# Masked attention with residual, then per-token channel convolution with bias

A Trainium2 kernel in raw Bass, and a series of changes to it. Each change is traced through the code, then its result is given.

`build_attention` projects each pair of heads, splits the result into high and low F32R parts, and forms scores with the row maximum subtracted and the mask offset added through the extra rows 64 to 66 of `keys2` and `quer2`. The scalar engine takes exponentials, Pool sums them for the denominators, the vector engine makes the low parts and maxima, and the tensor engine does every matmul into `sc`, `pv` and two shared `misc` banks. Each engine runs a first batch, a loop over the middle batches and a last batch; semaphores with computed counts order buffers and banks, and `USES` numbers each bank's uses. `build_conv` then reads `x1`, multiplies three bf16 parts by Toeplitz matrices built from `cond`, adds the bias and stores `out`.

## The inputs

The reference program's inputs, by name, type and shape:

~~~text
x: float32 [16, 512, 1024]
cond_2048: float32 [16, 1024]
L0_cond_Wq: float32 [512, 512]
L0_cond_Wo: float32 [512, 512]
L1_cond_b: float32 [1024]
~~~

## The kernel

This version passes the check below.

~~~python
import numpy as np
import concourse.bass as bass
from concourse import mybir
from contextlib import ExitStack
F32 = mybir.dt.float32
F32R = mybir.dt.float32r
BF16 = mybir.dt.bfloat16
ACT = mybir.ActivationFunctionType
ALU = mybir.AluOpType
AX = mybir.AxisListType
B, D, T = 16, 512, 1024
NH, DK = 8, 64
P = 128
HALF = 512
PAIRS = NH // 2
DT = D // P
KT = T // P
SCALE = DK ** -0.5
BIG = 1e30
BAND = 96
NP32, NPHI, NPLO = 4, 4, 2
LAG = 2
MAX_AT = {1: [0], 2: [1], 3: [2, 3], 4: [4], 5: [5, 6], 6: [7]}
VT_AT = {3: 0, 5: 1}
PROJ_AT = {2: 0, 4: 1}
OUT_AT = {(0, 1, 0): 0, (0, 1, 2): 1, (0, 1, 4): 2, (0, 1, 6): 3,
          (1, 0, 0): 4, (1, 0, 1): 5, (1, 0, 6): 6, (1, 0, 7): 7}
def misc_items(p, i, t, first_pair, out_prev, has_next_pair, has_next_head):
    items = []
    if i == 0 and t == 3 and not first_pair:
        items += [("den", 0), ("den", 1)]
    if has_next_head:
        for q in MAX_AT.get(t, []):
            items += [("max", q, 0), ("max", q, 1)]
        if t in VT_AT:
            items.append(("vt", VT_AT[t]))
    if i == 0 and t in PROJ_AT and has_next_pair:
        items.append(("proj", PROJ_AT[t]))
    if out_prev and (p, i, t) in OUT_AT:
        items.append(("out", OUT_AT[(p, i, t)]))
    if has_next_head and t == 7:
        items.append(("mt",))
    return items
def batch_items(first, last):
    steps = {}
    for p in range(PAIRS):
        for i in range(2):
            for t in range(KT):
                end = last and p == PAIRS - 1
                steps[(p, i, t)] = misc_items(p, i, t, first and p == 0, not first, not end, not (end and i == 1))
    return steps
HEAD_START = [("max", q, h) for q in range(KT) for h in range(2)] + [("vt", 0), ("vt", 1), ("mt",)]
PHASES = {
    "start": {"pair": [("proj", 0), ("proj", 1)], "head": HEAD_START},
    "first": batch_items(True, False),
    "mid": batch_items(False, False),
    "last": batch_items(False, True),
    "end": {"den": [("den", 0), ("den", 1)], "out": [("out", o) for o in range(2 * DT)]},
}
PER_BATCH = sum(len(x) for x in PHASES["mid"].values())
assert PER_BATCH % 2 == 0
def bank_uses():
    at, n = {}, 0
    for phase, steps in PHASES.items():
        for step, items in steps.items():
            for item in items:
                at[(phase, step, item)] = n
                n += 1
        if phase == "mid":
            n += PER_BATCH * (B - 3)
    return at
USES = bank_uses()
def build_attention(nc, x, cond, wqT, woT, x1):
    with ExitStack() as ctx:
        def sb(name, shape, dt):
            return ctx.enter_context(nc.sbuf_tensor(name, shape, dt))
        def ps(name, shape):
            return ctx.enter_context(nc.psum_tensor(name, shape, F32))
        def sem(name):
            return ctx.enter_context(nc.semaphore(name))
        wq = sb("wq", [P, DT, D], F32)
        wo = sb("wo", [P, PAIRS, D], F32)
        ident = sb("ident", [P, P], F32)
        ident_r = sb("ident_r", [P, P], F32R)
        pick = sb("pick", [P, 2, P], F32)
        xb = sb("xb", [P, DT, T], F32)
        mask = sb("mask", [P, T], F32)
        mask8 = sb("mask8", [KT, P], F32)
        off8 = sb("off8", [KT, P], F32R)
        hi = sb("hi", [P, T], F32R)
        lo = sb("lo", [P, T], F32R)
        mhi = sb("mhi", [P, T], F32R)
        mlo = sb("mlo", [P, T], F32R)
        keys = sb("keys", [P, 2, T], F32R)
        quer = sb("quer", [P, 2, T], F32R)
        keys2 = sb("keys2", [BAND, 2, T], F32R)
        quer2 = sb("quer2", [BAND, 2, T], F32R)
        val = sb("val", [P, 2, KT, P], F32R)
        mx = sb("mx", [P, 2 * KT], F32)
        mrow = sb("mrow", [P, KT], F32)
        mneg = sb("mneg", [KT, P], F32)
        mparts = sb("mparts", [KT, 3, P], F32R)
        p32 = sb("p32", [P, NP32, T], F32)
        phi = sb("phi", [P, NPHI, T], F32R)
        plo = sb("plo", [P, NPLO, T], F32R)
        psumk = sb("psumk", [P, 4, T], F32)
        ca = sb("ca", [P, T], F32)
        cb = sb("cb", [P, T], F32)
        rden = sb("rden", [P, T], F32)
        cnorm = sb("cnorm", [P, T], F32)
        ct = sb("ct", [P, PAIRS, T], F32)
        xo = sb("xo", [P, 2, T], F32)
        sc = ps("sc", [P, 2, T])
        pv = ps("pv", [P, T])
        misc = ps("misc", [P, 2, HALF])
        s_const = sem("s_const")
        s_ident = sem("s_ident")
        s_x = sem("s_x")
        s_mask8 = sem("s_mask8")
        s_off8 = sem("s_off8")
        bank_full = [sem("bank_full0"), sem("bank_full1")]
        bank_free = [sem("bank_free0"), sem("bank_free1")]
        s_hi = sem("s_hi")
        s_lo = sem("s_lo")
        s_masked = sem("s_masked")
        s_ops = [sem("s_ops0"), sem("s_ops1")]
        s_rows = [sem("s_rows0"), sem("s_rows1")]
        s_zero = sem("s_zero")
        s_val = sem("s_val")
        s_mx = sem("s_mx")
        s_mrow = sem("s_mrow")
        s_mneg = sem("s_mneg")
        s_mphi = sem("s_mphi")
        s_mparts = sem("s_mparts")
        s_sc = sem("s_sc")
        s_p32 = sem("s_p32")
        s_phi = sem("s_phi")
        s_plo = sem("s_plo")
        s_sum = sem("s_sum")
        s_pv = sem("s_pv")
        s_cab = sem("s_cab")
        s_rden = sem("s_rden")
        s_cadd = sem("s_cadd")
        s_cnorm = sem("s_cnorm")
        s_ct = sem("s_ct")
        s_xo_in = [sem("s_xo_in0"), sem("s_xo_in1")]
        s_xo = sem("s_xo")
        s_xo_out = [sem("s_xo_out0"), sem("s_xo_out1")]
        def head(b, p, i):
            return b * NH + 2 * p + i
        def pair(b, p):
            return b * PAIRS + p
        def bank(phase, b, step, item):
            n = USES[(phase, step, item)]
            if phase == "mid":
                return n % 2, n // 2 + (b - 1) * (PER_BATCH // 2)
            return n % 2, n // 2
        def following(b, p, i):
            if i == 0:
                return b, p, 1
            return (b, p + 1, 0) if p < PAIRS - 1 else (b + 1, 0, 0)
        def next_pair(b, p):
            return (b, p + 1) if p < PAIRS - 1 else (b + 1, 0)
        def before(b, p):
            return (b, p - 1) if p > 0 else (b - 1, PAIRS - 1)
        def run(eng, start, batch, end):
            start()
            batch("first", 0)
            with eng.Fori(1, B - 1) as b:
                batch("mid", b)
            batch("last", B - 1)
            end()
        def half(h):
            return slice(h * HALF, (h + 1) * HALF)
        def tok(t):
            return slice(t * P, (t + 1) * P)
        x_v = x.rearrange("b (k p) t -> b p k t", p=P)
        cond_v = cond.rearrange("b (o t) -> b o t", o=1)
        block = ctx.enter_context(nc.Block())
        @block.sync
        def _(sp):
            def load_x(b, staged):
                if staged is not None:
                    sp.wait_ge(s_masked, staged)
                sp.dma_start(xb[:], x_v[b]).then_inc(s_x, 16)
                sp.dma_start(mask[:], cond_v[b].to_broadcast([P, T])).then_inc(s_x, 16)
            def load_mask8(b, used):
                if used is not None:
                    sp.wait_ge(s_mparts, used)
                sp.dma_start(mask8[:], cond[b].rearrange("(k n) -> k n", n=P)).then_inc(s_mask8, 16)
            def operands(b, p, i, free):
                if free is not None:
                    sp.wait_ge(s_sc, free)
                sp.wait_ge(s_masked, 2 * pair(b, p) + 2)
                src = slice(DK * i, DK * i + DK)
                for dst, part in ((keys[0:DK, i, :], hi), (keys[DK:P, i, :], lo), (quer[0:DK, i, :], mhi),
                                  (quer[DK:P, i, :], mhi), (keys2[0:DK, i, :], hi), (quer2[0:DK, i, :], mlo)):
                    sp.dma_start(dst.bitcast(F32), part[src, :].bitcast(F32)).then_inc(s_ops[i], 16)
            def rows(b, p, i):
                sp.wait_ge(s_mparts, head(b, p, i) + 1)
                for r in range(3):
                    sp.dma_start(quer2[DK + r:DK + r + 1, i, :].bitcast(F32),
                                 mparts[:, r, :].bitcast(F32)).then_inc(s_rows[i], 16)
                sp.dma_start(keys2[DK + 2:DK + 3, i, :].bitcast(F32), off8[:].bitcast(F32)).then_inc(s_rows[i], 16)
            def context(b, p):
                sp.wait_ge(s_cnorm, pair(b, p) + 1)
                sp.dma_start(ct[:, p, :], cnorm[:]).then_inc(s_ct, 16)
            def load_xo(b, m, wait):
                if wait:
                    sp.wait_ge(s_xo_out[m % 2], b * 32 + 16 * (m // 2))
                sp.dma_start(xo[:, m % 2, :], x_v[b][:, m, :]).then_inc(s_xo_in[m % 2], 16)
            def store_xo(b, m):
                sp.wait_ge(s_xo, b * 2 * DT + 2 * m + 2)
                sp.dma_start(x1[b].rearrange("(k p) t -> k p t", p=P)[m], xo[:, m % 2, :]).then_inc(s_xo_out[m % 2], 16)
            def start():
                sp.dma_start(wq[:], wqT.rearrange("(k p) e -> p k e", p=P)).then_inc(s_const, 16)
                load_x(0, None)
                load_mask8(0, None)
                sp.dma_start(wo[:], woT.rearrange("(k p) e -> p k e", p=P)).then_inc(s_const, 16)
                operands(0, 0, 0, None)
                sp.wait_ge(s_zero, 3)
                rows(0, 0, 0)
            def batch(phase, b):
                for p in range(PAIRS):
                    for i in range(2):
                        end = phase == "last" and p == PAIRS - 1
                        nb, np_, ni = following(b, p, i)
                        if not (end and i == 1):
                            first = phase == "first" and p == 0 and i == 0
                            operands(nb, np_, ni, None if first else head(b, p, i) * KT)
                        if i == 1 and p > 0:
                            context(b, p - 1)
                        if phase != "first" and (p, i) == (0, 0):
                            load_xo(b - 1, 0, True)
                            load_xo(b - 1, 1, True)
                            context(b - 1, PAIRS - 1)
                        if phase != "first" and (p, i) == (0, 1):
                            store_xo(b - 1, 0)
                            store_xo(b - 1, 1)
                        if phase != "last" and (p, i) == (2, 1):
                            load_x(b + 1, 2 * pair(b, 3) + 2)
                        if not (end and i == 1):
                            rows(nb, np_, ni)
                        if phase != "first" and (p, i) == (0, 1):
                            load_xo(b - 1, 2, True)
                            load_xo(b - 1, 3, True)
                        if phase != "first" and (p, i) == (1, 0):
                            store_xo(b - 1, 2)
                            store_xo(b - 1, 3)
                        if phase != "last" and (p, i) == (3, 0):
                            load_mask8(b + 1, head(b, 3, 1) + 1)
            def end():
                load_xo(B - 1, 0, True)
                load_xo(B - 1, 1, True)
                context(B - 1, PAIRS - 1)
                store_xo(B - 1, 0)
                load_xo(B - 1, 2, True)
                store_xo(B - 1, 1)
                load_xo(B - 1, 3, True)
                store_xo(B - 1, 2)
                store_xo(B - 1, 3)
                for s in s_xo_out:
                    sp.wait_ge(s, 32 * B)
            run(sp, start, batch, end)
        @block.tensor
        def _(pe):
            def take(phase, b, step, item):
                k, n = bank(phase, b, step, item)
                if not isinstance(n, int) or n > 0:
                    pe.wait_ge(bank_free[k], n)
                return misc[:, k, :], bank_full[k]
            def project(phase, b, p, step, h):
                out, full = take(phase, b, step, ("proj", h))
                nb, np_ = (b, p) if phase == "start" else next_pair(b, p)
                if h == 0 and np_ == 0:
                    pe.wait_ge(s_x, 32 * nb + 32)
                for k in range(DT):
                    last = pe.matmul(out, wq[:, k, np_ * P:(np_ + 1) * P], xb[:, k, half(h)],
                                     start=(k == 0), stop=(k == DT - 1))
                last.then_inc(full, 1)
            def ops_ready(b, p, i):
                pe.wait_ge(s_ops[i], 96 * (pair(b, p) + 1))
            def maxima(phase, b, step, item, nxt):
                out, full = take(phase, b, step, item)
                _, q, h = item
                if q == 0 and h == 0:
                    ops_ready(*nxt)
                i = nxt[2]
                pe.matmul(out, keys[:, i, tok(q)], quer[:, i, half(h)], start=True, stop=True).then_inc(full, 1)
            def values(phase, b, step, item, nxt):
                out, full = take(phase, b, step, item)
                for k in range(4):
                    last = pe.transpose(out[:, tok(k)].bitcast(F32R), keys[:, nxt[2], tok(4 * item[1] + k)], ident_r[:])
                last.then_inc(full, 1)
            def max_rows(phase, b, step, item, nxt):
                out, full = take(phase, b, step, item)
                pe.wait_ge(s_mrow, head(*nxt) + 1)
                pe.transpose(out[0:KT, 0:P], mrow[:], ident[:]).then_inc(full, 1)
            def denominators(phase, b, step, item, prev):
                out, full = take(phase, b, step, item)
                pe.wait_ge(s_sum, 7 * (head(*prev, 1) + 1))
                for i in range(2):
                    last = pe.matmul(out, pick[:, i, :], psumk[:, 2 * (prev[1] % 2) + i, half(item[1])],
                                     start=(i == 0), stop=(i == 1))
                last.then_inc(full, 1)
            def out_project(phase, b, step, item, prev_b):
                out, full = take(phase, b, step, item)
                m, h = item[1] // 2, item[1] % 2
                if item[1] == 0:
                    pe.wait_ge(s_ct, 64 * (prev_b + 1))
                for k in range(PAIRS):
                    last = pe.matmul(out, wo[:, k, m * P:(m + 1) * P], ct[:, k, half(h)],
                                     start=(k == 0), stop=(k == PAIRS - 1))
                last.then_inc(full, 1)
            def scores(b, p, i, t, first):
                n = head(b, p, i) * KT + t
                if not (first and t < 2):
                    pe.wait_ge(s_phi, n - 1)
                if t == 0:
                    pe.wait_ge(s_rows[i], 64 * (pair(b, p) + 1))
                for h in range(2):
                    pe.matmul(sc[:, t % 2, half(h)], keys[:, i, tok(t)], quer[:, i, half(h)], start=True, stop=False)
                    last = pe.matmul(sc[:, t % 2, half(h)], keys2[:, i, tok(t)], quer2[:, i, half(h)],
                                     start=False, stop=True)
                last.then_inc(s_sc, 1)
            def context(b, p, i, t, first):
                n = head(b, p, i) * KT + t
                if t == 0:
                    pe.wait_ge(s_val, 2 * head(b, p, i) + 2)
                    if not first:
                        pe.wait_ge(s_cab, head(b, p, i))
                pe.wait_ge(s_phi, n + 1)
                pe.wait_ge(s_plo, n + 1)
                for h in range(2):
                    pe.matmul(pv[:, half(h)], val[:, i, t, :], phi[:, t % NPHI, half(h)], start=(t == 0), stop=False)
                    last = pe.matmul(pv[:, half(h)], val[:, i, t, :], plo[:, t % NPLO, half(h)],
                                     start=False, stop=(t == KT - 1))
                last.then_inc(s_pv, 1)
            def do(phase, b, p, step, items, nxt):
                for item in items:
                    if item[0] == "proj":
                        project(phase, b, p, step, item[1])
                    elif item[0] == "max":
                        maxima(phase, b, step, item, nxt)
                    elif item[0] == "vt":
                        values(phase, b, step, item, nxt)
                    elif item[0] == "mt":
                        max_rows(phase, b, step, item, nxt)
                    elif item[0] == "den":
                        denominators(phase, b, step, item, before(b, p))
                    elif item[0] == "out":
                        out_project(phase, b, step, item, b - 1)
            def start():
                pe.wait_ge(s_const, 32)
                pe.wait_ge(s_ident, 4)
                do("start", 0, 0, "pair", PHASES["start"]["pair"], None)
                do("start", 0, 0, "head", PHASES["start"]["head"], (0, 0, 0))
            def batch(phase, b):
                for p in range(PAIRS):
                    for i in range(2):
                        for t in range(KT):
                            first = phase == "first" and p == 0 and i == 0
                            scores(b, p, i, t, first)
                            def lagging():
                                if t >= LAG:
                                    context(b, p, i, t - LAG, first)
                                elif not first:
                                    hb, hp, hi_ = (b, p, 0) if i == 1 else (*before(b, p), 1)
                                    context(hb, hp, hi_, KT + t - LAG, False)
                            if t != LAG:
                                lagging()
                            do(phase, b, p, (p, i, t), PHASES[phase][(p, i, t)], following(b, p, i))
                            if t == LAG:
                                lagging()
            def end():
                for t in range(KT - LAG, KT):
                    context(B - 1, PAIRS - 1, 1, t, False)
                for item in PHASES["end"]["den"]:
                    denominators("end", B - 1, "den", item, (B - 1, PAIRS - 1))
                for item in PHASES["end"]["out"]:
                    out_project("end", B - 1, "out", item, B - 1)
            run(pe, start, batch, end)
        @block.scalar
        def _(act):
            def high_part(phase, b, p, step, h):
                k, n = bank(phase, b, step, ("proj", h))
                nb, np_ = (b, p) if phase == "start" else next_pair(b, p)
                act.wait_ge(bank_full[k], n + 1)
                if h == 0 and phase != "start":
                    for s in s_ops:
                        act.wait_ge(s, 96 * pair(nb, np_))
                act.activation(hi[:, half(h)], misc[:, k, :], ACT.Copy).then_inc(s_hi, 1)
            def values(phase, b, step, item, nxt):
                k, n = bank(phase, b, step, item)
                act.wait_ge(bank_full[k], n + 1)
                if phase != "start" and not (phase == "first" and step[0] == 0 and step[1] == 0):
                    act.wait_ge(s_pv, (head(*nxt) - 1) * KT)
                act.activation(val[:, nxt[2], 4 * item[1]:4 * item[1] + 4, :],
                               misc[:, k, :].rearrange("p (k n) -> p k n", n=P), ACT.Copy).then_inc(s_val, 1)
                act.wait_ge(s_val, 2 * head(*nxt) + item[1] + 1)
                act.sem_inc(bank_free[k], 1)
            def copy_context(b, p, i):
                act.wait_ge(s_pv, (head(b, p, i) + 1) * KT)
                if i == 0 and not (isinstance(b, int) and b == 0 and p == 0):
                    act.wait_ge(s_cnorm, pair(b, p))
                act.activation(ca[DK * i:DK * i + DK, :], pv[0:DK, :], ACT.Copy)
                act.activation(cb[DK * i:DK * i + DK, :], pv[DK:P, :], ACT.Copy).then_inc(s_cab, 1)
            def exponentials(b, p, i, t, first):
                n = head(b, p, i) * KT + t
                act.wait_ge(s_sc, n + 1)
                if not (first and t < NP32):
                    act.wait_ge(s_sum, 7 * head(b, p, i) + (max(t - NP32, 1) if t >= NP32 else t + NP32 - 7))
                    act.wait_ge(s_plo, n - NP32 + 1)
                act.activation(p32[:, t % NP32, :], sc[:, t % 2, :], ACT.Exp, scale=SCALE).then_inc(s_p32, 1)
                if not (first and t < NPHI):
                    act.wait_ge(s_pv, n - NPHI + 1)
                act.activation(phi[:, t % NPHI, :], sc[:, t % 2, :], ACT.Exp, scale=SCALE).then_inc(s_phi, 1)
            def do(phase, b, p, step, items, nxt):
                for item in items:
                    if item[0] == "proj":
                        high_part(phase, b, p, step, item[1])
                    elif item[0] == "vt":
                        values(phase, b, step, item, nxt)
            def start():
                do("start", 0, 0, "pair", PHASES["start"]["pair"], None)
                do("start", 0, 0, "head", PHASES["start"]["head"], (0, 0, 0))
            def batch(phase, b):
                for p in range(PAIRS):
                    for i in range(2):
                        for t in range(KT):
                            first = phase == "first" and p == 0 and i == 0
                            exponentials(b, p, i, t, first)
                            if t == LAG - 1 and not first:
                                copy_context(*((b, p, 0) if i == 1 else (*before(b, p), 1)))
                            do(phase, b, p, (p, i, t), PHASES[phase][(p, i, t)], following(b, p, i))
            def end():
                copy_context(B - 1, PAIRS - 1, 1)
            run(act, start, batch, end)
        @block.gpsimd
        def _(pool):
            def constants():
                pool.memset(ident[:], 0.0).then_inc(s_ident, 1)
                pool.memset(pick[:], 0.0).then_inc(s_ident, 1)
                pool.wait_ge(s_ident, 2)
                pool.affine_select(out=ident[:], in_=ident[:], compare_op=ALU.not_equal, fill=1.0, base=0,
                                   pattern=[[-1, P]], channel_multiplier=1).then_inc(s_ident, 1)
                for i in range(2):
                    pool.memset(pick[:, i, DK * i:DK * i + DK], 1.0)
                pool.wait_ge(s_ident, 3)
                pool.tensor_copy(ident_r[:], ident[:]).then_inc(s_ident, 1)
            def add(b, p, i, t, first):
                n = head(b, p, i) * KT + t
                acc = psumk[:, 2 * (p % 2) + i, :]
                pool.wait_ge(s_p32, n + 1)
                if t == 1:
                    if not (isinstance(b, int) and b == 0 and p < 2):
                        pool.wait_ge(s_rden, 2 * (pair(b, p) - 1))
                    pool.tensor_tensor(acc, p32[:, 0, :], p32[:, 1, :], ALU.add).then_inc(s_sum, 1)
                else:
                    pool.wait_ge(s_sum, 7 * head(b, p, i) + t - 1)
                    pool.tensor_tensor(acc, acc, p32[:, t % NP32, :], ALU.add).then_inc(s_sum, 1)
            def batch(phase, b):
                for p in range(PAIRS):
                    for i in range(2):
                        for t in range(1, KT):
                            add(b, p, i, t, phase == "first" and p == 0 and i == 0)
            run(pool, constants, batch, lambda: None)
        @block.vector
        def _(dve):
            def constants():
                dve.memset(keys2[DK:BAND, :, :].bitcast(F32), 0.0).then_inc(s_zero, 1)
                dve.memset(quer2[DK:BAND, :, :].bitcast(F32), 0.0).then_inc(s_zero, 1)
                dve.wait_ge(s_zero, 2)
                dve.memset(keys2[DK:DK + 2, :, :].bitcast(F32), 1.0).then_inc(s_zero, 1)
            def low_part(phase, b, p, step, h):
                k, n = bank(phase, b, step, ("proj", h))
                nb, np_ = (b, p) if phase == "start" else next_pair(b, p)
                j2 = 2 * pair(nb, np_) + h + 1
                dve.wait_ge(s_hi, j2)
                dve.tensor_tensor(lo[:, half(h)], misc[:, k, :], hi[:, half(h)].bitcast(F32),
                                  ALU.subtract).then_inc(s_lo, 1)
                if h == 0 and np_ == 0:
                    dve.wait_ge(s_x, 32 * nb + 32)
                dve.tensor_tensor(mhi[:, half(h)], hi[:, half(h)].bitcast(F32), mask[:, half(h)], ALU.mult)
                dve.wait_ge(s_lo, j2)
                dve.sem_inc(bank_free[k], 1)
                dve.tensor_tensor(mlo[:, half(h)], lo[:, half(h)].bitcast(F32), mask[:, half(h)],
                                  ALU.mult).then_inc(s_masked, 1)
            def maxima(phase, b, step, item, nxt):
                k, n = bank(phase, b, step, item)
                _, q, h = item
                dve.wait_ge(bank_full[k], n + 1)
                if q == 0 and h == 0 and phase != "start":
                    dve.wait_ge(s_mrow, head(*nxt))
                dve.tensor_reduce(mx[:, 2 * q + h:2 * q + h + 1], misc[:, k, :], AX.X, ALU.max).then_inc(bank_free[k], 1)
                if q == KT - 1 and h == 1:
                    for kk in range(2):
                        m = USES[(phase, step, ("max", q, kk))]
                        base = (b - 1) * (PER_BATCH // 2) if phase == "mid" else 0
                        dve.wait_ge(bank_free[m % 2], m // 2 + 1 + base)
                    if phase != "start":
                        dve.wait_ge(s_mparts, head(*nxt))
                    v = mx[:].rearrange("p (q h) -> p h q", h=2)
                    dve.tensor_tensor(mrow[:], v[:, 0, :], v[:, 1, :], ALU.max).then_inc(s_mrow, 1)
            def max_rows(phase, b, step, item, nxt):
                g = head(*nxt)
                k, n = bank(phase, b, step, item)
                if phase != "start":
                    pb, pp, pi = (nxt[0], nxt[1], 0) if nxt[2] == 1 else (*before(nxt[0], nxt[1]), 1)
                    dve.wait_ge(s_rows[pi], 64 * (pair(pb, pp) + 1))
                if nxt[1] == 0 and nxt[2] == 0:
                    dve.wait_ge(s_mask8, 16 * nxt[0] + 16)
                    dve.tensor_copy(mparts[:, 2, :], mask8[:])
                    dve.tensor_scalar(off8[:], mask8[:], -1.0, BIG, ALU.add, ALU.mult)
                dve.wait_ge(bank_full[k], n + 1)
                dve.scalar_tensor_tensor(out=mneg[:], in0=misc[0:KT, k, 0:P], scalar=-1.0, in1=mask8[:],
                                         op0=ALU.mult, op1=ALU.mult).then_inc(s_mneg, 1)
                dve.wait_ge(s_mneg, g + 1)
                dve.sem_inc(bank_free[k], 1)
                dve.tensor_copy(mparts[:, 0, :], mneg[:]).then_inc(s_mphi, 1)
                dve.wait_ge(s_mphi, g + 1)
                dve.tensor_tensor(mparts[:, 1, :], mneg[:], mparts[:, 0, :].bitcast(F32),
                                  ALU.subtract).then_inc(s_mparts, 1)
            def denominators(phase, b, step, item, prev):
                k, n = bank(phase, b, step, item)
                h = item[1]
                dve.wait_ge(bank_full[k], n + 1)
                j = pair(*prev)
                if h == 0 and not (isinstance(j, int) and j == 0):
                    dve.wait_ge(s_cnorm, j)
                dve.reciprocal(rden[:, half(h)], misc[:, k, :]).then_inc(s_rden, 1)
                dve.wait_ge(s_rden, 2 * j + h + 1)
                dve.sem_inc(bank_free[k], 1)
                if h == 1:
                    dve.wait_ge(s_cab, head(*prev, 1) + 1)
                    dve.tensor_tensor(ca[:], ca[:], cb[:], ALU.add).then_inc(s_cadd, 1)
                    dve.wait_ge(s_cadd, j + 1)
                    if not (isinstance(j, int) and j == 0):
                        dve.wait_ge(s_ct, 16 * j)
                    dve.tensor_tensor(cnorm[:], ca[:], rden[:], ALU.mult).then_inc(s_cnorm, 1)
            def residual(phase, b, step, item, prev_b):
                k, n = bank(phase, b, step, item)
                m, h = item[1] // 2, item[1] % 2
                if h == 0:
                    dve.wait_ge(s_xo_in[m % 2], prev_b * 32 + 16 * (m // 2) + 16)
                dve.wait_ge(bank_full[k], n + 1)
                o = xo[:, m % 2, half(h)]
                dve.tensor_tensor(o, misc[:, k, :], o, ALU.add).then_inc(s_xo, 1)
                dve.wait_ge(s_xo, prev_b * 2 * DT + item[1] + 1)
                dve.sem_inc(bank_free[k], 1)
            def split(b, p, i, t, first):
                n = head(b, p, i) * KT + t
                dve.wait_ge(s_phi, n + 1)
                if not (first and t < NPLO):
                    dve.wait_ge(s_pv, n - NPLO + 1)
                dve.tensor_tensor(plo[:, t % NPLO, :], p32[:, t % NP32, :], phi[:, t % NPHI, :].bitcast(F32),
                                  ALU.subtract).then_inc(s_plo, 1)
            def do(phase, b, p, step, items, nxt):
                for item in items:
                    if item[0] == "proj":
                        low_part(phase, b, p, step, item[1])
                    elif item[0] == "max":
                        maxima(phase, b, step, item, nxt)
                    elif item[0] == "mt":
                        max_rows(phase, b, step, item, nxt)
                    elif item[0] == "den":
                        denominators(phase, b, step, item, before(b, p))
                    elif item[0] == "out":
                        residual(phase, b, step, item, b - 1)
            def start():
                constants()
                do("start", 0, 0, "pair", PHASES["start"]["pair"], None)
                do("start", 0, 0, "head", PHASES["start"]["head"], (0, 0, 0))
            def batch(phase, b):
                for p in range(PAIRS):
                    for i in range(2):
                        for t in range(KT):
                            first = phase == "first" and p == 0 and i == 0
                            if t > 0:
                                split(b, p, i, t - 1, first)
                            elif not first:
                                hb, hp, hh = (b, p, 0) if i == 1 else (*before(b, p), 1)
                                split(hb, hp, hh, KT - 1, False)
                            do(phase, b, p, (p, i, t), PHASES[phase][(p, i, t)], following(b, p, i))
            def end():
                split(B - 1, PAIRS - 1, 1, KT - 1, False)
                for item in PHASES["end"]["den"]:
                    denominators("end", B - 1, "den", item, (B - 1, PAIRS - 1))
                for item in PHASES["end"]["out"]:
                    residual("end", B - 1, "out", item, B - 1)
            run(dve, start, batch, end)
TG = P
CH = 16
NG = P // CH
NC = D // CH
TAPS = B
NB = 2
ROUNDS = B // NB
PER_BANK = HALF // (NB * NC)
FILLS = TG // PER_BANK
NBANK = 8
def build_conv(nc, x1, cond, bias, out):
    with ExitStack() as ctx:
        def sb(name, shape, dt):
            return ctx.enter_context(nc.sbuf_tensor(name, shape, dt))
        def sem(name):
            return ctx.enter_context(nc.semaphore(name))
        toep = sb("toep", [P, 2, TG, P], BF16)
        taps = sb("taps", [P, CH, TG], F32)
        keep = sb("keep", [P, 2, P], F32)
        eye = sb("eye", [P, P], F32)
        own = sb("own", [P, CH], F32)
        brow = sb("brow", [P, TG], F32)
        xin = sb("xin", [P, 2, NB, NC, TG], F32)
        parts = sb("parts", [P, 3, NB, NC, TG], BF16)
        acc = [ctx.enter_context(nc.psum_tensor(f"acc{k}", [P, HALF], F32)) for k in range(NBANK)]
        s_taps = sem("s_taps")
        s_keep = sem("s_keep")
        s_own = sem("s_own")
        s_toep = sem("s_toep")
        s_toep_p = sem("s_toep_p")
        s_in = [sem("s_in0"), sem("s_in1")]
        s_p0 = sem("s_p0")
        s_r0 = sem("s_r0")
        s_p1 = sem("s_p1")
        s_p2 = sem("s_p2")
        s_bank = sem("s_bank")
        s_res = sem("s_res")
        s_out = [sem("s_out0"), sem("s_out1")]
        block = ctx.enter_context(nc.Block())
        def view(t, b, g):
            return t[b, :, g * TG:(g + 1) * TG].rearrange("(c l) n -> l c n", l=CH)
        @block.sync
        def _(sp):
            for l in range(CH):
                for g in range(NG):
                    c = cond[:, g * TG:(g + 1) * TG].rearrange("(o j) n -> o j n", o=1)
                    k = g * CH + l
                    sp.dma_start(taps[k:k + 1, 0:CH - l, :], c[:, l:CH, :]).then_inc(s_taps, 16)
                    if l:
                        sp.dma_start(taps[k:k + 1, CH - l:CH, :], c[:, 0:l, :]).then_inc(s_taps, 16)
            for g in range(NG):
                b = bias[g * TG:(g + 1) * TG].rearrange("(o n) -> o n", o=1)
                sp.dma_start(brow[g * CH:(g + 1) * CH, :], b.to_broadcast([CH, TG])).then_inc(s_taps, 16)
            def load(r, k):
                for j in range(NB):
                    for g in range(NG):
                        sp.dma_start(xin[g * CH:(g + 1) * CH, k, j], view(x1, r * NB + j, g)).then_inc(s_in[k], 16)
            def store(r, k):
                sp.wait_ge(s_res, FILLS * (r + 1))
                for j in range(NB):
                    for g in range(NG):
                        sp.dma_start(view(out, r * NB + j, g), xin[g * CH:(g + 1) * CH, k, j]).then_inc(s_out[k], 16)
            for r in range(2):
                load(r, r)
            for r in range(ROUNDS):
                store(r, r % 2)
                if r + 2 < ROUNDS:
                    sp.wait_ge(s_out[r % 2], 16 * NB * NG * (r // 2 + 1))
                    load(r + 2, r % 2)
            for k in range(2):
                sp.wait_ge(s_out[k], 16 * NB * NG * (ROUNDS // 2))
        N_TAPS = 16 * (NG * (2 * CH - 1) + NG)
        ON_DVE = 11
        @block.gpsimd
        def _(pool):
            pool.memset(keep[:], 1.0).then_inc(s_keep, 1)
            pool.memset(eye[:], 0.0).then_inc(s_keep, 1)
            pool.wait_ge(s_keep, 2)
            m = keep[:, 0, :].rearrange("p (g l) -> p g l", l=CH)
            pool.affine_select(out=m, in_=m, compare_op=ALU.is_ge, fill=0.0, base=0,
                               pattern=[[CH, NG], [1, CH]], channel_multiplier=-1).then_inc(s_keep, 1)
            m1 = keep[:, 1, :].rearrange("p (g l) -> p g l", l=CH)
            pool.affine_select(out=m1, in_=m1, compare_op=ALU.is_ge, fill=0.0, base=-1,
                               pattern=[[-CH, NG], [-1, CH]], channel_multiplier=1).then_inc(s_keep, 1)
            pool.wait_ge(s_keep, 4)
            pool.affine_select(out=m, in_=m, compare_op=ALU.is_ge, fill=0.0, base=0,
                               pattern=[[-CH, NG], [0, CH]], channel_multiplier=1).then_inc(s_keep, 1)
            pool.affine_select(out=m1, in_=m1, compare_op=ALU.is_ge, fill=0.0, base=CH - 1,
                               pattern=[[CH, NG], [0, CH]], channel_multiplier=-1).then_inc(s_keep, 1)
            pool.affine_select(out=eye[:], in_=eye[:], compare_op=ALU.not_equal, fill=1.0, base=0,
                               pattern=[[-1, P]], channel_multiplier=1).then_inc(s_keep, 1)
            pool.wait_ge(s_keep, 7)
            pool.wait_ge(s_taps, N_TAPS)
            for l in range(ON_DVE, CH):
                pool.tensor_tensor(toep[:, 1].rearrange("p n (g l) -> p n g l", l=CH)[:, :, :, l],
                                   taps[:, CH - 1 - l, :].unsqueeze(2).to_broadcast([P, TG, NG]),
                                   keep[:, 1].rearrange("p (o g l) -> p o g l", o=1, l=CH)[:, :, :, l].to_broadcast([P, TG, NG]),
                                   ALU.mult).then_inc(s_toep_p, 1)
            for r in range(ROUNDS):
                pool.wait_ge(s_p0, r + 1)
                x = xin[:, r % 2]
                pool.tensor_tensor(x, x, parts[:, 0], ALU.subtract).then_inc(s_r0, 1)
        @block.scalar
        def _(act):
            for r in range(ROUNDS):
                act.wait_ge(s_in[r % 2], 16 * NB * NG * (r // 2 + 1))
                if r:
                    act.wait_ge(s_bank, FILLS * r)
                act.activation(parts[:, 0], xin[:, r % 2], ACT.Copy).then_inc(s_p0, 1)
                act.wait_ge(s_r0, r + 1)
                act.activation(parts[:, 1], xin[:, r % 2], ACT.Copy).then_inc(s_p1, 1)
        @block.vector
        def _(dve):
            dve.wait_ge(s_keep, 7)
            dve.tensor_reduce(own[:], eye[:].rearrange("p (g l) -> p l g", l=CH), AX.X, ALU.max).then_inc(s_own, 1)
            dve.wait_ge(s_own, 1)
            dve.wait_ge(s_taps, N_TAPS)
            for w in range(2):
                for l in range(CH if w == 0 else ON_DVE):
                    o = toep[:, w].rearrange("p n (g l) -> p n g l", l=CH)[:, :, :, l]
                    c = taps[:, CH - 1 - l, :].unsqueeze(2).to_broadcast([P, TG, NG])
                    m = keep[:, w].rearrange("p (o g l) -> p o g l", o=1, l=CH)[:, :, :, l].to_broadcast([P, TG, NG])
                    if w == 0:
                        dve.scalar_tensor_tensor(out=o, in0=c, scalar=own[:, l:l + 1], in1=m,
                                                 op0=ALU.add, op1=ALU.mult).then_inc(s_toep, 1)
                    else:
                        dve.tensor_tensor(o, c, m, ALU.mult).then_inc(s_toep, 1)
            for r in range(ROUNDS):
                dve.wait_ge(s_p1, r + 1)
                dve.tensor_tensor(parts[:, 2], xin[:, r % 2], parts[:, 1], ALU.subtract).then_inc(s_p2, 1)
                dve.wait_ge(s_p2, r + 1)
                for f in range(FILLS):
                    dve.wait_ge(s_bank, FILLS * r + f + 1)
                    n = slice(f * PER_BANK, (f + 1) * PER_BANK)
                    dve.tensor_tensor(xin[:, r % 2, :, :, n].rearrange("p b c n -> p (b c) n"),
                                      acc[f % NBANK][:].rearrange("p (n k) -> p k n", n=PER_BANK),
                                      brow[:, n].rearrange("p (o n) -> p o n", o=1).to_broadcast([P, NB * NC, PER_BANK]),
                                      ALU.add).then_inc(s_res, 1)
        @block.tensor
        def _(pe):
            pe.wait_ge(s_toep, CH + ON_DVE)
            pe.wait_ge(s_toep_p, CH - ON_DVE)
            for r in range(ROUNDS):
                pe.wait_ge(s_p2, r + 1)
                for f in range(FILLS):
                    if r or f >= NBANK:
                        pe.wait_ge(s_res, FILLS * r + f + 1 - NBANK)
                    for n in range(PER_BANK):
                        tok = f * PER_BANK + n
                        o = acc[f % NBANK][:, n * NB * NC:(n + 1) * NB * NC].rearrange("p (b c) -> p b c", b=NB)
                        for k in range(3):
                            last = pe.matmul(o, toep[:, 0, tok, :], parts[:, k, :, :, tok],
                                             start=(k == 0), stop=False, skip_group_check=True)
                        for k in range(3):
                            last = pe.matmul(o[:, :, 1:NC], toep[:, 1, tok, :], parts[:, k, :, 0:NC - 1, tok],
                                             start=False, stop=(k == 2), skip_group_check=True)
                    last.then_inc(s_bank, 1)
def build(nc, x, cond, wqT, woT, bias, x1, out):
    build_attention(nc, x, cond, wqT, woT, x1)
    build_conv(nc, x1, cond, bias, out)
def kernel(x, cond_2048, L0_cond_Wq, L0_cond_Wo, L1_cond_b):
    import concourse.bacc as bacc
    from concourse.bass_utils import run_bass_kernel_spmd
    nc = bacc.Bacc("TRN2", target_bir_lowering=False, num_devices=1)
    arrays = {
        "x": np.ascontiguousarray(x),
        "cond": np.ascontiguousarray(cond_2048),
        "wqT": np.ascontiguousarray(np.asarray(L0_cond_Wq).T),
        "woT": np.ascontiguousarray(np.asarray(L0_cond_Wo).T),
        "bias": np.ascontiguousarray(L1_cond_b),
    }
    aps = [nc.dram_tensor(k, a.shape, mybir.dt.from_np(a.dtype), kind="ExternalInput").ap() for k, a in arrays.items()]
    x1 = nc.dram_tensor("x1", (B, D, T), F32, kind="Internal").ap()
    out = nc.dram_tensor("out", (B, D, T), F32, kind="ExternalOutput").ap()
    build(nc, *aps, x1, out)
    r = run_bass_kernel_spmd(nc, [arrays], core_ids=[0])
    return r.results[0]["out"]
~~~

## The check

Each version is built for the chip and then run in the instruction-level simulator with its race detector on. The run must end, and the outputs must be finite and agree with the reference within bounds. A version can fail by a data race (a PSUM bank conflict among them), a semaphore race, a deadlock, NaN or inf, wrong values, a read of memory that it has not written, or a refusal by the build. The simulator fills memory that was never written with NaN and refuses most reads of bytes that still belong to an earlier tile.

## Change 1, to the kernel above

~~~diff
--- before.py
+++ after.py
@@ -175,7 +175,6 @@
         def tok(t):
             return slice(t * P, (t + 1) * P)
         x_v = x.rearrange("b (k p) t -> b p k t", p=P)
-        cond_v = cond.rearrange("b (o t) -> b o t", o=1)
         block = ctx.enter_context(nc.Block())
         @block.sync
         def _(sp):
@@ -183,7 +182,7 @@
                 if staged is not None:
                     sp.wait_ge(s_masked, staged)
                 sp.dma_start(xb[:], x_v[b]).then_inc(s_x, 16)
-                sp.dma_start(mask[:], cond_v[b].to_broadcast([P, T])).then_inc(s_x, 16)
+                sp.dma_start(mask[:], cond[b:b + 1, :].to_broadcast([P, T])).then_inc(s_x, 16)
             def load_mask8(b, used):
                 if used is not None:
                     sp.wait_ge(s_mparts, used)
@@ -193,15 +192,19 @@
                     sp.wait_ge(s_sc, free)
                 sp.wait_ge(s_masked, 2 * pair(b, p) + 2)
                 src = slice(DK * i, DK * i + DK)
-                for dst, part in ((keys[0:DK, i, :], hi), (keys[DK:P, i, :], lo), (quer[0:DK, i, :], mhi),
-                                  (quer[DK:P, i, :], mhi), (keys2[0:DK, i, :], hi), (quer2[0:DK, i, :], mlo)):
-                    sp.dma_start(dst.bitcast(F32), part[src, :].bitcast(F32)).then_inc(s_ops[i], 16)
+                sp.dma_start(keys[0:DK, i, :], hi[src, :]).then_inc(s_ops[i], 16)
+                sp.dma_start(keys[DK:P, i, :], lo[src, :]).then_inc(s_ops[i], 16)
+                sp.dma_start(quer[0:DK, i, :], mhi[src, :]).then_inc(s_ops[i], 16)
+                sp.dma_start(quer[DK:P, i, :], mhi[src, :]).then_inc(s_ops[i], 16)
+                sp.dma_start(keys2[0:DK, i, :], hi[src, :]).then_inc(s_ops[i], 16)
+                sp.dma_start(quer2[0:DK, i, :], mlo[src, :]).then_inc(s_ops[i], 16)
             def rows(b, p, i):
                 sp.wait_ge(s_mparts, head(b, p, i) + 1)
                 for r in range(3):
-                    sp.dma_start(quer2[DK + r:DK + r + 1, i, :].bitcast(F32),
-                                 mparts[:, r, :].bitcast(F32)).then_inc(s_rows[i], 16)
-                sp.dma_start(keys2[DK + 2:DK + 3, i, :].bitcast(F32), off8[:].bitcast(F32)).then_inc(s_rows[i], 16)
+                    sp.dma_start(quer2[DK + r:DK + r + 1, i, :].rearrange("o (k n) -> o k n", n=P),
+                                 mparts[:, r:r + 1, :].rearrange("k o n -> o k n")).then_inc(s_rows[i], 16)
+                sp.dma_start(keys2[DK + 2:DK + 3, i, :].rearrange("o (k n) -> o k n", n=P),
+                             off8[:].rearrange("(o k) n -> o k n", o=1)).then_inc(s_rows[i], 16)
             def context(b, p):
                 sp.wait_ge(s_cnorm, pair(b, p) + 1)
                 sp.dma_start(ct[:, p, :], cnorm[:]).then_inc(s_ct, 16)
@@ -218,7 +221,7 @@
                 load_mask8(0, None)
                 sp.dma_start(wo[:], woT.rearrange("(k p) e -> p k e", p=P)).then_inc(s_const, 16)
                 operands(0, 0, 0, None)
-                sp.wait_ge(s_zero, 3)
+                sp.wait_ge(s_zero, 2)
                 rows(0, 0, 0)
             def batch(phase, b):
                 for p in range(PAIRS):
@@ -231,7 +234,7 @@
                         if i == 1 and p > 0:
                             context(b, p - 1)
                         if phase != "first" and (p, i) == (0, 0):
-                            load_xo(b - 1, 0, True)
+                            load_xo(b - 1, 0, phase != "mid1")
                             load_xo(b - 1, 1, True)
                             context(b - 1, PAIRS - 1)
                         if phase != "first" and (p, i) == (0, 1):
@@ -352,7 +355,7 @@
                         out_project(phase, b, step, item, b - 1)
             def start():
                 pe.wait_ge(s_const, 32)
-                pe.wait_ge(s_ident, 4)
+                pe.wait_ge(s_ident, 5)
                 do("start", 0, 0, "pair", PHASES["start"]["pair"], None)
                 do("start", 0, 0, "head", PHASES["start"]["head"], (0, 0, 0))
             def batch(phase, b):
@@ -441,13 +444,17 @@
             def constants():
                 pool.memset(ident[:], 0.0).then_inc(s_ident, 1)
                 pool.memset(pick[:], 0.0).then_inc(s_ident, 1)
+                pool.memset(keys2[DK:BAND, :, :].bitcast(F32), 0.0).then_inc(s_zero, 1)
+                pool.memset(quer2[DK:BAND, :, :].bitcast(F32), 0.0).then_inc(s_zero, 1)
                 pool.wait_ge(s_ident, 2)
                 pool.affine_select(out=ident[:], in_=ident[:], compare_op=ALU.not_equal, fill=1.0, base=0,
                                    pattern=[[-1, P]], channel_multiplier=1).then_inc(s_ident, 1)
                 for i in range(2):
                     pool.memset(pick[:, i, DK * i:DK * i + DK], 1.0)
+                pool.wait_ge(s_zero, 2)
+                pool.memset(keys2[DK:DK + 2, :, :].bitcast(F32), 1.0).then_inc(s_zero, 1)
                 pool.wait_ge(s_ident, 3)
-                pool.tensor_copy(ident_r[:], ident[:]).then_inc(s_ident, 1)
+                pool.tensor_copy(ident_r[:], ident[:]).then_inc(s_ident, 2)
             def add(b, p, i, t, first):
                 n = head(b, p, i) * KT + t
                 acc = psumk[:, 2 * (p % 2) + i, :]
@@ -467,11 +474,6 @@
             run(pool, constants, batch, lambda: None)
         @block.vector
         def _(dve):
-            def constants():
-                dve.memset(keys2[DK:BAND, :, :].bitcast(F32), 0.0).then_inc(s_zero, 1)
-                dve.memset(quer2[DK:BAND, :, :].bitcast(F32), 0.0).then_inc(s_zero, 1)
-                dve.wait_ge(s_zero, 2)
-                dve.memset(keys2[DK:DK + 2, :, :].bitcast(F32), 1.0).then_inc(s_zero, 1)
             def low_part(phase, b, p, step, h):
                 k, n = bank(phase, b, step, ("proj", h))
                 nb, np_ = (b, p) if phase == "start" else next_pair(b, p)
@@ -568,7 +570,6 @@
                     elif item[0] == "out":
                         residual(phase, b, step, item, b - 1)
             def start():
-                constants()
                 do("start", 0, 0, "pair", PHASES["start"]["pair"], None)
                 do("start", 0, 0, "head", PHASES["start"]["head"], (0, 0, 0))
             def batch(phase, b):
~~~

The keys2 and quer2 memsets move to the Pool engine, the s_zero and s_ident waits become 2 and 5, and the DMAs in operands and rows lose bitcast(F32), those in rows also being rearranged. Two things are to be checked: whether the sync queue may issue those DMAs on F32R tiles, and whether the ones in keys2[DK:DK + 2] are written before scores reads them.

`hi`, `lo`, `mhi`, `mlo`, `keys`, `quer`, `keys2` and `quer2` are all allocated as F32R. In sync's `start`, the loads of `wq`, `xb`, `mask`, `mask8` and `wo` have F32 on both sides; then comes `operands(0, 0, 0, None)`. Its first DMA is `sp.dma_start(keys[0:DK, i, :], hi[src, :])`, F32R to F32R. The Trainium skill's "DMA: Bandwidth & Descriptors" says a float32r source is read as float32, so a float32r destination always casts, and a casting DMA may be issued from GpSimd only. Sync may not issue this one, and the build refuses it.

Pool zeroes rows 64 to 95 of `keys2` and `quer2`, waits for `s_zero` at 2, writes the ones, then copies `ident_r`, which takes `s_ident` from 3 to 5. Each Q7 core works in order and the copy completes on all eight, so `pe.wait_ge(s_ident, 5)` puts the ones before `scores`.

More faults exist. `rows` moves the partition axis of `mparts` out of dim 0, but it is called after `operands`. Pool's `keys2` memset follows `pick`'s on other cores without a wait, which matters only in a run.

Verdict: the build refuses it.

Result: the version was refused by the build.

~~~text
ValueError: only gpsimd can initiate dmas that cast (dtypes that differ, or float32r to float32r), but attempted to cast in_=AP(tensor=SBTensorHandle(name='hi', shape=VecI64([128, 1024]), dtype=dt.float32r, base_partition=0, manual_sbuf_range=None, manual_base_name=None, donated_from=None), offset=0, ap=[[1024, 64], [1, 1024]], const_val=None, runtime_checks=(), dep_tracking_offset=None) to out=AP(tensor=SBTensorHandle(name='keys', shape=VecI64([128, 2, 1024]), dtype=dt.float32r, base_partition=0, manual_sbuf_range=None, manual_base_name=None, donated_from=None), offset=0, ap=[[2048, 64], [1, 1024]], const_val=None, runtime_checks=(), dep_tracking_offset=None)
  line 267, in _: run(sp, start, batch, end)
  line 167, in run: start()
  line 223, in start: operands(0, 0, 0, None)
[cut]
~~~

## Change 2, to the kernel above

~~~diff
--- before.py
+++ after.py
@@ -218,7 +218,7 @@
                 load_mask8(0, None)
                 sp.dma_start(wo[:], woT.rearrange("(k p) e -> p k e", p=P)).then_inc(s_const, 16)
                 operands(0, 0, 0, None)
-                sp.wait_ge(s_zero, 3)
+                sp.wait_ge(s_zero, 2)
                 rows(0, 0, 0)
             def batch(phase, b):
                 for p in range(PAIRS):
@@ -231,7 +231,7 @@
                         if i == 1 and p > 0:
                             context(b, p - 1)
                         if phase != "first" and (p, i) == (0, 0):
-                            load_xo(b - 1, 0, True)
+                            load_xo(b - 1, 0, phase != "mid1")
                             load_xo(b - 1, 1, True)
                             context(b - 1, PAIRS - 1)
                         if phase != "first" and (p, i) == (0, 1):
~~~

The sync engine's start waits for s_zero at 2 instead of 3, and the wait argument of one load_xo call becomes a comparison of phase with "mid1". Two things are to be checked: whether the third memset, of keys2[DK:DK + 2], is still ordered before the matmuls in scores read it, and whether load_xo still waits on s_xo_out[0] in every phase that run passes.

The vector engine's first two memsets zero rows 64 to 95 of `keys2` and `quer2` and bring `s_zero` to 2; the third writes ones into rows 64 and 65 of `keys2`. After the wait at 2, `rows(0, 0, 0)` writes rows 64 to 66 of `quer2` and row 66 of `keys2`, all zeroed by then and none of them holding the ones.

`rows` itself begins with `sp.wait_ge(s_mparts, head(b, p, i) + 1)`, here 1. The subtract closing `max_rows` raises it, with 27 vector instructions between it and the third memset on a strict FIFO queue. `scores` at `t == 0` waits for `s_rows[0]` at 64, four DMAs of 16. So memset, `s_mparts`, `rows` and matmuls form one chain.

`load_xo(b - 1, 0, phase != "mid1")` sits under `phase != "first"`. `run` passes only "first", "mid" and "last", so the comparison is true at each call. The wait on `s_xo_out[0]` stays at 32 per earlier batch: two stores of 16 each. Both places hold.

Verdict: it passes the check.

Result: the version passed the check.

## Change 3, to the kernel above

~~~diff
--- before.py
+++ after.py
@@ -199,9 +199,10 @@
             def rows(b, p, i):
                 sp.wait_ge(s_mparts, head(b, p, i) + 1)
                 for r in range(3):
-                    sp.dma_start(quer2[DK + r:DK + r + 1, i, :].bitcast(F32),
-                                 mparts[:, r, :].bitcast(F32)).then_inc(s_rows[i], 16)
-                sp.dma_start(keys2[DK + 2:DK + 3, i, :].bitcast(F32), off8[:].bitcast(F32)).then_inc(s_rows[i], 16)
+                    sp.dma_start(quer2[DK + r:DK + r + 1, i, :].bitcast(F32).rearrange("o (k n) -> o k n", n=P),
+                                 mparts[:, r:r + 1, :].bitcast(F32).rearrange("k o n -> o k n")).then_inc(s_rows[i], 16)
+                sp.dma_start(keys2[DK + 2:DK + 3, i, :].bitcast(F32).rearrange("o (k n) -> o k n", n=P),
+                             off8[:].bitcast(F32).rearrange("(o k) n -> o k n", o=1)).then_inc(s_rows[i], 16)
             def context(b, p):
                 sp.wait_ge(s_cnorm, pair(b, p) + 1)
                 sp.dma_start(ct[:, p, :], cnorm[:]).then_inc(s_ct, 16)
~~~

The four DMAs in rows keep bitcast(F32) but view both sides with three axes, placing an axis of one in front of the source's partition axis. Two things are to be checked: whether each source view still reads the eight partitions of mparts or off8, and whether each element reaches position k * P + n of its row in quer2 or keys2.

`mparts` is allocated `[KT, 3, P]` and `off8` `[KT, P]`, so dim 0 of each is eight partitions. `mparts[:, r:r + 1, :]` keeps them in `k`. The pattern `"k o n -> o k n"` then puts `o`, of size 1, in dim 0 and makes `k` a later axis whose step is a whole partition. The Trainium skill's "SBUF — State Buffer" says an operand takes its partitions from dim 0 alone, and that every later dim is an element step along the partition. A view with one partition in dim 0 cannot name the eight that hold the data. The build refuses it as sync's `start` calls `rows(0, 0, 0)`, at `r` = 0. `bitcast(F32)` keeps the DMA from casting but leaves the axes as they are.

The destination is in order: `"o (k n) -> o k n"` with `n=P` leaves the partition axis in dim 0 and splits 1024 columns into 8 by 128, so element (k, n) lies at k * 128 + n. The `off8` view, `"(o k) n -> o k n"`, also pushes the partitions out of dim 0. It stands after the loop over `r`, so the `mparts` line stops the build first.

Verdict: the build refuses it.

Result: the version was refused by the build.

~~~text
AssertionError: Cannot rearrange SBTensorHandle or PSumTensorHandle across different partitions
  line 265, in _: run(sp, start, batch, end)
  line 167, in run: start()
  line 223, in start: rows(0, 0, 0)
  line 203, in rows: mparts[:, r:r + 1, :].bitcast(F32).rearrange("k o n -> o k n")).then_inc(s_rows[i], 16)
~~~
